# A change to a kernel

A Trainium2 kernel in raw Bass for eight cores. Each change is traced through the code before it is run; then its result is given, and at the end why.

## The inputs

From the reference program:

~~~python
kernel_name = 'mk_recurrent_d1_jaxref_1024_9c03bb'
def setup_inputs(seed: int = 0):
    np.random.seed(seed)
    _w = jnp.asarray
    def _L0_attn_setup():
        import jax, jax.numpy as jnp
        import numpy as np
        EMBED_DIM = 1024
        NUM_HEADS = 16
        HEAD_DIM = EMBED_DIM // NUM_HEADS
        BATCH = 2
        SEQ = 2048
        key = jax.random.key(seed)
        ks = jax.random.split(key, 9)
        f16 = jnp.float16
        def w(k):
            return (jax.random.normal(k, (EMBED_DIM, EMBED_DIM), dtype=jnp.float32) * 0.02).astype(f16)
        def b(k):
            return (jax.random.normal(k, (EMBED_DIM,), dtype=jnp.float32) * 0.02).astype(f16)
        hidden = (jax.random.normal(ks[0], (BATCH, SEQ, EMBED_DIM), dtype=jnp.float32) * 0.5).astype(f16)
        return {'hidden_states': hidden, 'wq': w(ks[1]), 'bq': b(ks[2]), 'wk': w(ks[3]), 'bk': b(ks[4]), 'wv': w(ks[5]), 'bv': b(ks[6]), 'wo': w(ks[7]), 'bo': b(ks[8])}
    _L0_attn_in = _L0_attn_setup()
    def _L0_ffn_setup():
        import jax, jax.numpy as jnp
        import numpy as np
        R = 64
        key = jax.random.key(seed)
        k1, k2, k3 = jax.random.split(key, 3)
        B, S, D_IN, D_OUT = (8, 4096, 1024, 1024)
        x = jax.random.normal(k1, (B, S, D_IN), dtype=jnp.float32)
        weight = jax.random.normal(k2, (D_OUT, D_IN), dtype=jnp.float32) * (1.0 / np.sqrt(D_IN))
        disha = jax.random.normal(k3, (R, D_OUT), dtype=jnp.float32) * 0.01
        return {'x': x, 'weight': weight, 'disha': disha}
    _L0_ffn_in = _L0_ffn_setup()
    _d = {
        "L0_attn_hidden_states": _L0_attn_in["hidden_states"],
        "L0_attn_wq": _L0_attn_in["wq"],
        "L0_attn_bq": _L0_attn_in["bq"],
        "L0_attn_wk": _L0_attn_in["wk"],
        "L0_attn_bk": _L0_attn_in["bk"],
        "L0_attn_wv": _L0_attn_in["wv"],
        "L0_attn_bv": _L0_attn_in["bv"],
        "L0_attn_wo": _L0_attn_in["wo"],
        "L0_attn_bo": _L0_attn_in["bo"],
        "L0_ffn_weight": _L0_ffn_in["weight"],
        "L0_ffn_disha": _L0_ffn_in["disha"],
    }
    _x0 = _d["L0_attn_hidden_states"]
    _d["L0_attn_hidden_states"] = jax.random.normal(jax.random.fold_in(jax.random.key(seed), 1), (8, 2048, 1024), dtype=_x0.dtype)
    del _x0
    return _d
~~~

## The kernel

This version passes the check below. Parts that the changes do not touch are left out, as marked.

~~~python
import numpy as np
import concourse.bass as bass
import concourse.mybir as mybir
from concourse.bass_utils import run_bass_kernel_spmd
from contextlib import ExitStack
F32 = mybir.dt.float32
F16 = mybir.dt.float16
AF = mybir.ActivationFunctionType
ALU = mybir.AluOpType
T, E, H, D = 2048, 1024, 16, 64
NP = 128
NTT = T // NP
ECH = E // NP
NTC = 4
NPAIR = H // 2
MM_US = 0.2155
EXP_SET = "natural_log_exp_and_others"
def batches():
    out, u = [], 0
    for tc in range(NTC):
        for p in range(NPAIR):
            for sc in range(0, 4 * tc + 4, 2):
                out.append((tc, p, [(u + i, sc + i, max(0, sc + i - 4 * tc) * NP) for i in range(2)]))
                u += 2
    return out
def fillers(tc):
    q = []
    n = 4 * (tc + 1)
    for p in range(1, NPAIR):
        q += [("K", tc, p), ("Q", tc, p)]
        if tc < 3:
            if 2 <= p <= 5:
                q.append(("T", n + p - 2))
            if p <= 4:
                q.append(("LN", n + p - 1))
        if tc == 0 and p >= 4:
            q += [("WEFF", 2 * p - 8), ("WEFF", 2 * p - 7)]
        if tc == 1 and p <= 4:
            q += [("WEFF", 2 * p + 6), ("WEFF", 2 * p + 7)]
        if (tc, p) in GATES:
            q.append(("GB",) + GATES[tc, p])
    if tc < 3:
        q += [("V", tt, h) for tt in range(n, n + 4) for h in range(2)]
        q += [("K", tc + 1, 0), ("Q", tc + 1, 0)]
        if (tc, 8) in GATES:
            q.append(("GB",) + GATES[tc, 8])
    else:
        q += [("GB", 14, 15), ("WO",), ("GAP", 40)]
        q += [("O", tt, h) for tt in range(12) for h in range(2)]
    return q
GATES = {(1, 5): (0, 1), (1, 8): (2, 3), (2, 2): (4, 5), (2, 5): (6, 7), (2, 8): (8, 9), (3, 3): (10, 11),
         (3, 7): (12, 13)}
WEIGHT = {"T": 2, "LN": 0, "WEFF": 0, "WO": 0, "GB": 4 * ECH}
BOUNDARY = 16
def weight(w):
    return w[1] if w[0] == "GAP" else WEIGHT.get(w[0], ECH)
def schedule():
    order, due, tiles = [], [], []
    now = [0.0]
    bs = batches()
    def later(us, *token):
        due.append((now[0] + us, len(due), token))
    burst = [False]
    def advance(us):
        now[0] += us
        for d in sorted(x for x in due if x[0] <= now[0]):
            if not (burst[0] and d[2][0] in ("LNR", "LNA", "XL")):
                due.remove(d)
                order.append(d[2])
    def tile(kind, *which):
        n = len(tiles)
        tiles.append((kind,) + which)
        return n
    def evict(n):
        kind = tiles[n][0]
        order.append(("EV", n) + tiles[n])
        if kind == "Q" and tiles[n][1] * 8 + tiles[n][2] + 3 < 32:
            order.append(("WQK", tiles[n][1] * 8 + tiles[n][2] + 3))
        if kind == "V" and tiles[n][1:] == (NTT - 1, 1):
            order.append(("BO",))
        if kind == "O":
            tt, h = tiles[n][1:]
            later(2.5, "ST", tt, h)
            if h == 1 and tt + 2 < 12:
                later(2.5, "XR", tt + 2)
            if (tt, h) == (3, 1):
                order.append(("XF",))
    def whole(kind, *which):
        n = tile(kind, *which)
        if kind == "T":
            order.append(("T", n) + which)
            advance(0.6)
        else:
            order.append(("MM", n, 0, ECH))
            advance(ECH * MM_US)
        evict(n)
    def ln(tt):
        order.append(("LNS", tt))
        later(2.5, "LNR", tt)
        later(4.0, "LNA", tt)
        if tt + 2 < NTT:
            later(5.5, "XL", tt + 2)
    for c in range(3):
        order.append(("WQK", c))
    order += [("LNS", 0), ("LNR", 0), ("LNS", 1), ("LNR", 1), ("LNA", 0)]
    for tt in range(4):
        n = tile("T", tt)
        order.append(("T", n, tt))
        evict(n)
        if tt < 2:
            order += [("LNS", tt + 2), ("LNR", tt + 2)]
        if tt < 3:
            order.append(("LNA", tt + 1))
        for h in range(2):
            whole("V", tt, h)
    for tt in (4, 5):
        order.append(("XL", tt))
    order += [("WL", 0), ("WL", 1)]
    whole("K", 0, 0)
    whole("Q", 0, 0)
    cur = [None, 0]
    def fill(q, count):
        done = 0
        while done < count and (q or cur[0] is not None):
            if cur[0] is None:
                w = q.pop(0)
                if w[0] == "LN":
                    ln(w[1])
                    continue
                if w[0] == "WEFF":
                    order.append(w)
                    if w[1] + 2 < 2 * ECH:
                        order.append(("WL", w[1] + 2))
                    continue
                if w[0] == "WO":
                    order.append(w)
                    continue
                if w[0] == "GAP":
                    done += w[1]
                    continue
                if w[0] == "T":
                    whole(*w)
                    done += 2
                    continue
                if w[0] == "GB":
                    order.append(("SILU",))
                    burst[0] = True
                    for tt in w[1:]:
                        for h in range(2):
                            whole("G", tt, h)
                    burst[0] = False
                    order.append(("EXP",))
                    done += 4 * ECH
                    continue
                cur[0], cur[1] = tile(*w), 0
            n, a = cur
            b = min(ECH, a + count - done)
            order.append(("MM", n, a, b))
            advance((b - a) * MM_US)
            done += b - a
            cur[1] = b
            if b == ECH:
                evict(n)
                cur[0] = None
        return done
    lag = []
    def values(b):
        tc, p, units = bs[b]
        order.append(("PV", b))
        advance(sum(2 * (512 - off) for _, _, off in units) / 2400)
        if units[1][1] == 4 * tc + 3:
            k = tc * 8 + p
            order.append(("LNK", k))
            if k < 31:
                later(2.2, "NRM", k)
            return True
        return False
    xb = [(tt, h) for tt in range(12, 16) for h in range(2)]
    for tc in range(NTC):
        q = fillers(tc)
        total = sum(weight(w) for w in q)
        columns = sum(1024 - u[0][2] - u[1][2] for c, _, u in bs if c == tc)
        seen = emitted = 0
        if tc == 3:
            order += [("XR", 0), ("XR", 1)]
        for b, (c, p, units) in enumerate(bs):
            if c != tc:
                continue
            if units[0][1] == 0:
                while p > 0 and any(w[0] in "KQ" and w[1:] == (tc, p) for w in q):
                    emitted += fill(q, ECH)
                if cur[0] is not None and tiles[cur[0]][0] in "KQ":
                    emitted += fill(q, ECH - cur[1])
            order += [("S", b), ("E", b, 0)]
            n = sum(512 - off for _, _, off in units)
            advance(n / 2400 + 0.2)
            lag.append(b)
            end = len(lag) > 2 and values(lag.pop(0))
            order.append(("E", b, 1))
            if tc == 3 and p >= 6 and units[0][1] % 4 == 2 and xb:
                order.append(("XB",) + xb.pop(0))
            seen += n
            want = max(total * seen // columns - emitted, BOUNDARY if end else 0)
            if want > 0:
                emitted += fill(q, want)
        emitted += fill(q, 10000)
    while lag:
        values(lag.pop(0))
    last = [tile("O", tt, h) for tt in range(12, 16) for h in range(2)]
    for n in last[:6]:
        order.append(("MM", n, 0, ECH - 1))
    order.append(("NRM", 31))
    for n in last[:6]:
        order.append(("MM", n, ECH - 1, ECH))
    for i, n in enumerate(last):
        if i >= 6:
            order.append(("MM", n, 0, ECH))
        order.append(("EV", n) + tiles[n])
        order.append(("ST",) + tiles[n][1:])
    advance(100.0)
    assert not due and not xb
    return order, tiles
def build_program():
    nc = bass.Bass("TRN2", target_bir_lowering=False)
    x_d = nc.dram_tensor("x", [T, E], F16, kind="ExternalInput").ap()
    wqk_d = nc.dram_tensor("wqk", [NPAIR, NP, 2 * ECH * NP], F16, kind="ExternalInput").ap()
    wv_d = nc.dram_tensor("wv", [2, NP, ECH, 512], F16, kind="ExternalInput").ap()
    wo_d = nc.dram_tensor("wo", [NP, ECH, E], F16, kind="ExternalInput").ap()
    wT_d = nc.dram_tensor("wT", [E, E], F32, kind="ExternalInput").ap()
    disha_d = nc.dram_tensor("disha", [64, E], F32, kind="ExternalInput").ap()
    bqk_d = nc.dram_tensor("bqk", [NP, 2 * ECH], F16, kind="ExternalInput").ap()
    bv_d = nc.dram_tensor("bv", [1, E], F16, kind="ExternalInput").ap()
    bo_d = nc.dram_tensor("bo", [1, E], F16, kind="ExternalInput").ap()
    tri_d = nc.dram_tensor("tri", [NP, NP], F16, kind="ExternalInput").ap()
    eye_d = nc.dram_tensor("eye", [NP, NP], F16, kind="ExternalInput").ap()
    out_d = nc.dram_tensor("out", [T, E], F32, kind="ExternalOutput").ap()
    base = (nc.sbuf_base + 31) // 32 * 32
    top = nc.sbuf_top
    used = 0
    def at(name, shape, dtype, off=None):
        nonlocal used
        per = int(np.prod(shape[1:])) * mybir.dt.size(dtype)
        if off is None:
            off = used
            used += (per + 31) // 32 * 32
        assert base + off + per <= top, (name, off, per, top - base)
        return nc.alloc_sbuf_tensor_at(name, shape, dtype, offset=base + off)
    KT = at("KT", [NP, ECH, T], F16)
    Vp = at("Vp", [NP, NTT, NPAIR, 192], F16)
    XG = at("XG", [NP, NTT + 1, ECH, NP], F16)
    o_QA = used
    QA = [at(f"QA{i}", [NP, ECH, 512], F16) for i in range(NTC - 1)]
# ... lines 253 to 255 left out
    wv = at("wv_sb", [NP, 2, ECH, 512], F16)
    wo = at("wo_sb", [NP, ECH, E], F16, o_weff)
    QA.append(at("QA3", [NP, ECH, 512], F16, o_wv))
    esb = [at(f"esb{i}", [NP, 512], F32, o_wv + 8192 + 2048 * i) for i in range(4)]
    o_wqk = used
    wqk = [at(f"wqk{i}", [NP, 2, ECH, NP], F16) for i in range(3)]
    o_PT = used
    PT = [at(f"PT{i}", [NP, 2, 512], F16) for i in range(6)]
    Rb = [at(f"Rb{i}", [NP, 512], F32) for i in range(2)]
    xin = [at(f"xin{i}", [NP, E], F16) for i in range(2)]
    o_xn = used
    xn = at("xn", [NP, E], F16)
    tmp = at("tmp", [NP, 512], F32, o_xn)
    tri = at("tri_sb", [NP, NP], F16)
    eye = at("eye_sb", [NP, NP], F16)
    o_bvo = used
    bvb = at("bvb", [NP, E], F16)
    bob = at("bob", [NP, E], F16, o_bvo)
# ... lines 274 to 288 left out
    ORDER, TILES = schedule()
    BS = batches()
    UNITS = [(u, tc, p, sc, off) for tc, p, units in BS for u, sc, off in units]
    masks = list(np.cumsum([1 if sc >= 4 * tc else 0 for _, tc, _, sc, _ in UNITS]))
    nth, seen = [], {}
    for t in TILES:
        nth.append(seen.get(t[0], 0))
        seen[t[0]] = nth[-1] + 1
    o_nth = {t[1:]: nth[n] for n, t in enumerate(TILES) if t[0] == "O"}
    tile_no = {t: n for n, t in enumerate(TILES)}
    def bank_of(n):
        k = n - (len(TILES) - 8)
        if k < 0 or k >= 6:
            return n % 2
        return (n % 2) if k < 2 else 2 + (k - 2)
    with ExitStack() as ctx:
        e = ctx.enter_context
        PSS = e(nc.psum_tensor("PSS", [NP, 4, 512], F32))
        PSO = e(nc.psum_tensor("PSO", [NP, 2, 512], F32))
        PSF = e(nc.psum_tensor("PSF", [NP, 2, 512], F32))
        sem = lambda n: e(nc.semaphore(n))
        s_eye, s_tri, s_bqk16, s_bv, s_bo, s_d2 = (sem(n) for n in ("s_eye", "s_tri", "s_bqk16", "s_bv", "s_bo", "s_d2"))
        s_wv = [sem(f"s_wv{i}") for i in range(2)]
        s_wo = sem("s_wo")
        s_wqk = [sem(f"s_wqk{i}") for i in range(3)]
        s_wt = [sem(f"s_wt{i}") for i in range(2)]
        s_xf = [sem(f"s_xf{i}") for i in range(4)]
        s_x = [sem(f"s_x{i}") for i in range(2)]
# ... lines 317 to 319 left out
        s_tile = sem("s_tile")
        s_ev = {k: sem(f"s_ev{k}") for k in "TVKQGO"}
        s_s, s_exp, s_mask, s_pv = sem("s_s"), sem("s_exp"), sem("s_mask"), sem("s_pv")
        s_lnl, s_rb, s_nrm = sem("s_lnl"), sem("s_rb"), sem("s_nrm")
        s_mul, s_add, s_addp, s_bog, s_xb = (sem(n) for n in ("s_mul", "s_add", "s_addp", "s_bog", "s_xb"))
        s_out = [sem(f"s_out{i}") for i in range(4)]
        s_outlast = sem("s_outlast")
        block = e(nc.Block())
        def ps(n):
            b = bank_of(n)
            return PSF[:, b, :] if b < 2 else PSS[:, b - 2, :]
        psT = [PSF.ap().bitcast(F16)[:, i, :] for i in range(2)]
        tri2 = bass.AP(tri.ap().tensor, tri.ap().offset, [list(tri.ap().ap[0]), [0, 2], [1, NP]])
        def out_buffer(m):
            return esb[m % 4] if m < 24 else elast[m - 24]
        def keys(tc, ec):
            return XG[:, 4 * tc + 1:4 * tc + 5, ec, :]
        @block.sync
        def sync_program(sp):
            sp.dma_start(out=xfirst[0][:], in_=x_d[0:NP, :]).then_inc(s_xf[0], 16)
            sp.dma_start(out=eye[:], in_=eye_d).then_inc(s_eye, 16)
            for tt in range(1, 3):
                sp.dma_start(out=xfirst[tt][:], in_=x_d[tt * NP:(tt + 1) * NP, :]).then_inc(s_xf[tt], 16)
            sp.dma_start(out=wv[:, 0], in_=wv_d[0]).then_inc(s_wv[0], 16)
            sp.dma_start(out=xfirst[3][:], in_=x_d[3 * NP:4 * NP, :]).then_inc(s_xf[3], 16)
            sp.dma_start(out=bvb[:], in_=bv_d.to_broadcast([NP, E])).then_inc(s_bv, 16)
            sp.dma_start(out=wv[:, 1], in_=wv_d[1]).then_inc(s_wv[1], 16)
            sp.dma_start(out=bqk16[:], in_=bqk_d).then_inc(s_bqk16, 16)
            sp.dma_start(out=tri[:], in_=tri_d).then_inc(s_tri, 16)
            for t in ORDER:
                if t[0] == "WQK":
                    c = t[1]
                    if c >= 3:
                        sp.wait_ge(s_tile, tile_no["Q", (c - 3) // 8, (c - 3) % 8] + 1)
                    sp.dma_start(out=wqk[c % 3][:], in_=wqk_d[c % 8].rearrange(
                        "p (a e o) -> p a e o", a=2, e=ECH)).then_inc(s_wqk[c % 3], 16)
                elif t[0] == "XL" and t[1] >= 4:
                    tt = t[1]
                    if tt >= 6:
                        sp.wait_ge(s_xn, tt - 1)
                    sp.dma_start(out=xin[tt % 2][:], in_=x_d[tt * NP:(tt + 1) * NP, :]).then_inc(s_x[tt % 2], 16)
                elif t[0] == "WL":
                    i, ec, h = t[1], t[1] // 2, t[1] % 2
# ... lines 363 to 369 left out
                elif t[0] == "BO":
                    sp.wait_ge(s_ev["V"], 2 * NTT)
                    sp.dma_start(out=bob[:], in_=bo_d.to_broadcast([NP, E])).then_inc(s_bo, 16)
                elif t[0] == "WO":
                    sp.wait_ge(s_tile, tile_no["G", NTT - 1, 1] + 1)
                    sp.dma_start(out=wo[:], in_=wo_d).then_inc(s_wo, 16)
                elif t[0] == "XR":
# ... lines 377 to 379 left out
                    else:
                        sp.wait_ge(s_add, 2 * tt - 2)
                    sp.dma_start(out=xin[tt % 2][:], in_=x_d[tt * NP:(tt + 1) * NP, :]).then_inc(s_x[tt % 2], 16)
                elif t[0] == "XF":
                    sp.wait_ge(s_tile, tile_no["O", 3, 1] + 1)
                    for i in range(4):
                        sp.dma_start(out=xlast[i][:], in_=x_d[(12 + i) * NP:(13 + i) * NP, :]).then_inc(s_xl, 16)
                elif t[0] == "ST":
                    _, tt, h = t
                    m = o_nth[tt, h]
                    if m >= 24 and m % 2 == 0:
                        sp.wait_ge(s_addp, (m - 24) // 2 + 1)
                    else:
                        sp.wait_ge(s_add, m + 1 if m < 24 else 24 + (m - 24) // 2 + 1)
                    sp.dma_start(out=out_d[tt * NP:(tt + 1) * NP, h * 512:(h + 1) * 512],
                                 in_=out_buffer(m)[:]).then_inc(s_out[m % 4] if m < 24 else s_outlast, 16)
            for i in range(4):
                sp.wait_ge(s_out[i], 16 * len(range(i, 24, 4)))
            sp.wait_ge(s_outlast, 16 * 8)
        @block.tensor
        def tensor_program(pe):
            pe.wait_ge(s_eye, 16)
            def bank_free(n):
                if n >= 2 and bank_of(n) < 2:
                    before = n - 2 if n < len(TILES) - 2 else n - 6
                    pe.wait_ge(s_ev[TILES[before][0]], nth[before] + 1)
            for t in ORDER:
                if t[0] == "T":
                    _, n, tt = t
                    pe.wait_ge(s_xn, tt + 1)
                    bank_free(n)
                    for j in range(ECH):
                        ins = pe.transpose(psT[n % 2][:, j * NP:(j + 1) * NP], xn[:, j * NP:(j + 1) * NP], eye[:])
                    ins.then_inc(s_tile, 1)
                elif t[0] == "MM":
                    _, n, a, b = t
                    kind, i, j = TILES[n]
                    if a == 0:
                        bank_free(n)
                        if kind == "V":
                            pe.wait_ge(s_ev["T"], i + 1)
                            pe.wait_ge(s_wv[j], 16)
                        elif kind in "KQ":
                            pe.wait_ge(s_ev["T"], 4 * i + 4)
                            pe.wait_ge(s_wqk[(8 * i + j) % 3], 16 * ((8 * i + j) // 3 + 1))
                        elif kind == "G":
                            pe.wait_ge(s_weff, 2 * ECH)
                        else:
                            pe.wait_ge(s_nrm, 8 * (i // 4) + 8 - (b < ECH and i >= 12))
                            pe.wait_ge(s_wo, 16)
                            if bank_of(n) >= 2:
                                pe.wait_ge(s_exp, len(UNITS))
                    elif kind == "O" and i >= 12:
                        pe.wait_ge(s_nrm, 32)
                    for ec in range(a, b):
                        if kind == "V":
# ... lines 436 to 445 left out
                    if b == ECH:
                        ins.then_inc(s_tile, 1)
                elif t[0] == "S":
                    tc, p, units = BS[t[1]]
                    if units[0][1] == 0:
                        pe.wait_ge(s_ev["K"], 8 * tc + p + 1)
                        pe.wait_ge(s_ev["Q"], 8 * tc + p + 1)
                    for i, (u, sc, off) in enumerate(units):
                        if u >= 2:
                            pe.wait_ge(s_exp, u - 1)
                        for h in range(2):
                            ins = pe.matmul(PSS[:, 2 * i + h, off:512],
# ... lines 458 to 460 left out
                elif t[0] == "PV":
                    tc, p, units = BS[t[1]]
                    for u, sc, off in units:
                        if sc >= 4 * tc:
                            pe.wait_ge(s_mask, int(masks[u]))
                        else:
                            pe.wait_ge(s_exp, u + 1)
                        if sc == 0 and u > 0:
                            pe.wait_ge(s_nrm, 8 * tc + p)
                        pe.wait_ge(s_ev["V"], 2 * sc + p // 4 + 1)
                        if u == 0:
                            pe.wait_ge(s_ones, 1)
                        first, last = sc == 0, sc == 4 * tc + 3
                        pe.matmul(PSO[:, 0, off:512], Vp[:, sc, p, 0:128], PT[u % 6][:, 0, off:512],
                                  start=first, stop=last)
                        pe.matmul(PSO[:, 1, off:512], Vp[:, sc, p, 64:192], PT[u % 6][:, 1, off:512],
                                  start=first, stop=last).then_inc(s_pv, 1)
        @block.vector
        def vector_program(dve):
            for t in ORDER:
                if t[0] == "LNS":
# ... lines 482 to 485 left out
                    else:
                        x = xin[tt % 2]
                        dve.wait_ge(s_x[tt % 2], 16 * (tt // 2 - 1))
                    if tt >= 2:
                        dve.wait_ge(s_mv, tt - 1)
# ... lines 491 to 496 left out
                elif t[0] == "LNA":
                    tt = t[1]
                    dve.wait_ge(s_rstd, tt + 1)
                    if tt >= 1:
                        dve.wait_ge(s_tile, tile_no["T", tt - 1] + 1)
                    x = xfirst[tt] if tt < 4 else xin[tt % 2]
                    dve.tensor_scalar(xn[:], x[:], mv[tt % 2][:, 0:1], rstd[tt % 2][:],
                                      ALU.subtract, ALU.mult).then_inc(s_xn, 1)
                elif t[0] == "WEFF":
                    ec, h = t[1] // 2, t[1] % 2
# ... lines 507 to 511 left out
                elif t[0] == "EV" and t[2] == "T" and t[3] >= 4:
                    _, n, _, tt = t
                    dve.wait_ge(s_tile, n + 1)
                    dve.tensor_copy(XG[:, tt + 1, :, :].rearrange("p a b -> p (a b)"), psT[n % 2]).then_inc(s_ev["T"], 1)
                elif t[0] == "EV" and t[2] == "V":
                    _, n, _, tt, h = t
                    if tt + h == 0:
                        dve.wait_ge(s_bv, 16)
                    dve.wait_ge(s_tile, n + 1)
                    v = Vp[:, tt, 4 * h:4 * h + 4, :]
                    v = bass.AP(v.tensor, v.offset, [list(v.ap[0]), [192, 4], [128, 2], [1, 64]])
                    dve.tensor_tensor(v, ps(n).rearrange("p (a b c) -> p a b c", a=4, b=2),
                                      bvb[:, h * 512:(h + 1) * 512].rearrange("p (a b c) -> p a b c", a=4, b=2),
                                      ALU.add).then_inc(s_ev["V"], 1)
                elif t[0] == "EV" and t[2] in "KQ":
                    _, n, kind, tc, p = t
                    if kind == "K" and tc + p == 0:
                        dve.wait_ge(s_bqk16, 16)
                        dve.tensor_copy(bqk[:], bqk16[:]).then_inc(s_cst, 1)
                        dve.wait_ge(s_cst, 1)
                    dve.wait_ge(s_tile, n + 1)
                    if kind == "K":
                        dve.tensor_scalar(KT[:, p, tc * 512:(tc + 1) * 512], ps(n), bqk[:, p:p + 1], None,
                                          ALU.add).then_inc(s_ev["K"], 1)
                    else:
                        if tc == 2 and p == 0:
                            dve.wait_ge(s_weff, 2 * ECH)
                        dve.tensor_scalar(QA[tc][:, p, :], ps(n), bqk[:, 8 + p:9 + p], None,
                                          ALU.add).then_inc(s_ev["Q"], 1)
                elif t[0] == "EV" and t[2] == "O":
                    _, n, _, tt, h = t
                    m = nth[n]
                    c = slice(h * 512, (h + 1) * 512)
                    g = XG[:, tt, 4 * h:4 * h + 4, :].rearrange("p a b -> p (a b)")
                    dve.wait_ge(s_tile, n + 1)
                    dve.wait_ge(s_ev["G"], 2 * tt + h + 1)
                    if m < 24:
                        if m == 0:
                            dve.wait_ge(s_bo, 16)
                        else:
                            dve.wait_ge(s_add, m)
                        dve.tensor_tensor(tmp[:], ps(n), bob[:, c], ALU.add).then_inc(s_ev["O"], 1)
                        dve.wait_ge(s_ev["O"], m + 1)
                        dve.tensor_tensor(tmp[:], tmp[:], g, ALU.mult).then_inc(s_mul, 1)
                        dve.wait_ge(s_mul, m + 1)
                        dve.wait_ge(s_x[tt % 2], 16 * (6 + tt // 2 + 1))
                        if m >= 4:
                            dve.wait_ge(s_out[m % 4], 16 * (m // 4))
                        dve.tensor_tensor(esb[m % 4][:], tmp[:], xin[tt % 2][:, c], ALU.add).then_inc(s_add, 1)
                    else:
                        if m == 30:
                            dve.wait_ge(s_addp, 1)
                            dve.wait_ge(s_add, 25)
                        t_m = tlast[(m - 24) % 6]
                        dve.tensor_tensor(t_m[:], ps(n), g, ALU.mult).then_inc(s_ev["O"], 1)
                        if m % 2 == 1:
                            dve.wait_ge(s_ev["O"], m + 1)
                            dve.wait_ge(s_xb, m - 23)
                            dve.tensor_tensor(out_buffer(m)[:], out_buffer(m)[:], t_m[:], ALU.add).then_inc(s_add, 1)
                elif t[0] == "NRM":
                    k = t[1]
                    tc, p = k // 8, k % 8
                    dve.wait_ge(s_rb, k + 1)
                    dve.tensor_tensor(QA[tc][0:64, p, :], PSO[0:64, 0, :], Rb[k % 2][0:64, :], ALU.mult)
                    dve.tensor_tensor(QA[tc][64:128, p, :], PSO[64:128, 1, :], Rb[k % 2][64:128, :],
                                      ALU.mult).then_inc(s_nrm, 1)
        @block.scalar
        def scalar_program(act):
            act.preload_act_table_set(EXP_SET)
            act.wait_ge(s_cst0, 1)
            for t in ORDER:
                if t[0] == "LNR":
                    tt = t[1]
                    act.wait_ge(s_mv, tt + 1)
                    if tt >= 2:
                        act.wait_ge(s_xn, tt - 1)
                    act.activation(lnv[tt % 2][:], mv[tt % 2][:, 1:2], AF.Ln, bias=epsc[:]).then_inc(s_ln, 1)
                    act.wait_ge(s_ln, tt + 1)
                    act.activation(rstd[tt % 2][:], lnv[tt % 2][:], AF.Exp, scale=-0.5).then_inc(s_rstd, 1)
                elif t[0] == "SILU":
                    act.preload_act_table(AF.Silu)
                elif t[0] == "EXP":
                    act.preload_act_table_set(EXP_SET)
                elif t[0] == "EV" and t[2] == "G":
                    _, n, _, tt, h = t
                    act.wait_ge(s_tile, n + 1)
                    g = XG[:, tt, 4 * h:4 * h + 4, :].rearrange("p a b -> p (a b)")
                    act.activation(g, ps(n), AF.Silu).then_inc(s_ev["G"], 1)
                elif t[0] == "EV" and t[2] == "T" and t[3] < 4:
                    _, n, _, tt = t
                    act.wait_ge(s_tile, n + 1)
                    act.activation(XG[:, tt + 1, :, :].rearrange("p a b -> p (a b)"), psT[n % 2],
                                   AF.Copy).then_inc(s_ev["T"], 1)
                elif t[0] == "E":
                    tc, p, units = BS[t[1]]
# ... lines 607 to 612 left out
                elif t[0] == "LNK":
# ... lines 614 to 618 left out
                    R = Rb[k % 2]
                    act.activation(R[0:64, :], PSO[64:128, 0, :], AF.Ln)
                    act.activation(R[64:128, :], PSO[0:64, 1, :], AF.Ln).then_inc(s_lnl, 1)
                    act.wait_ge(s_lnl, k + 1)
                    act.activation(R[:], R[:], AF.Exp, scale=-1.0).then_inc(s_rb, 1)
        @block.gpsimd
        def gpsimd_program(pool):
# ... lines 626 to 629 left out
            for t in ORDER:
                if t[0] == "S":
                    tc, p, units = BS[t[1]]
                    for u, sc, off in units:
                        if sc >= 4 * tc:
                            pool.wait_ge(s_exp, u + 1)
                            a = PT[u % 6][:, :, off:off + NP]
                            pool.tensor_tensor(a, a, tri2, ALU.mult).then_inc(s_mask, 1)
                elif t[0] == "XB":
                    _, tt, h = t
                    m = o_nth[tt, h]
                    c = slice(h * 512, (h + 1) * 512)
                    if m == 24:
                        pool.wait_ge(s_bo, 16)
                        pool.wait_ge(s_xl, 64)
                        pool.wait_ge(s_tile, tile_no["Q", 3, 7] + 1)
                    if m == 30:
                        pool.wait_ge(s_tile, tile_no["O", 7, 1] + 1)
                    pool.wait_ge(s_ev["G"], 2 * tt + h + 1)
                    g = XG[:, tt, 4 * h:4 * h + 4, :].rearrange("p a b -> p (a b)")
                    pool.tensor_tensor(out_buffer(m)[:], bob[:, c], g, ALU.mult).then_inc(s_bog, 1)
                    pool.wait_ge(s_bog, m - 23)
                    pool.tensor_tensor(out_buffer(m)[:], out_buffer(m)[:], xlast[tt - 12][:, c],
                                       ALU.add).then_inc(s_xb, 1)
                elif t[0] == "EV" and t[2] == "O":
                    _, n, _, tt, h = t
                    m = nth[n]
                    if m >= 24 and m % 2 == 0:
                        pool.wait_ge(s_ev["O"], m + 1)
                        pool.tensor_tensor(out_buffer(m)[:], out_buffer(m)[:], tlast[(m - 24) % 6][:],
                                           ALU.add).then_inc(s_addp, 1)
    return nc
def make_inputs(inputs):
    f16 = np.float16
    x = np.asarray(inputs["L0_attn_hidden_states"])
    wq = np.asarray(inputs["L0_attn_wq"])
    wk = np.asarray(inputs["L0_attn_wk"])
    wv = np.asarray(inputs["L0_attn_wv"])
# ... lines 668 to 673 left out
    disha = np.asarray(inputs["L0_ffn_disha"])
    def by_pair(a):
        return a.reshape(NPAIR, NP, ECH, NP).transpose(0, 3, 2, 1)
    def by_row(a):
        return np.ascontiguousarray(a.reshape(E, ECH, NP).transpose(2, 1, 0))
    common = dict(
        wqk=np.ascontiguousarray(np.stack([by_pair(wk), by_pair(wq)], axis=2)).reshape(NPAIR, NP, 2 * ECH * NP),
        wv=np.ascontiguousarray(by_row(wv).reshape(NP, ECH, 2, 512).transpose(2, 0, 1, 3)), wo=by_row(wo),
# ... lines 682 to 689 left out
    return [dict(x=np.ascontiguousarray(x[b]), **common) for b in range(8)]
def kernel(**inputs):
    in_maps = make_inputs(inputs)
    nc = build_program()
    res = run_bass_kernel_spmd(nc, in_maps, core_ids=list(range(8)))
    return np.stack([res.results[b]["out"] for b in range(8)], axis=0)
~~~

## The check

Each version is built for the chip and then run in the instruction-level simulator with its race detector on. The run must end, and the outputs must be finite and agree with the reference within bounds. A version can fail by a data race, a semaphore race, a deadlock, NaN or inf, wrong values, a read of memory that it has not written, or a refusal by the build. The simulator fills memory that was never written with NaN and refuses most reads of bytes that still belong to an earlier tile.

## Change 1, to the kernel above

~~~diff
--- before.py
+++ after.py
@@ -24,43 +24,35 @@
                 u += 2
     return out
 def fillers(tc):
-    q = []
-    n = 4 * (tc + 1)
-    for p in range(1, NPAIR):
-        q += [("K", tc, p), ("Q", tc, p)]
-        if tc < 3:
-            if 2 <= p <= 5:
-                q.append(("T", n + p - 2))
-            if p <= 4:
-                q.append(("LN", n + p - 1))
-        if tc == 0 and p >= 4:
-            q += [("WEFF", 2 * p - 8), ("WEFF", 2 * p - 7)]
-        if tc == 1 and p <= 4:
-            q += [("WEFF", 2 * p + 6), ("WEFF", 2 * p + 7)]
-        if (tc, p) in GATES:
-            q.append(("GB",) + GATES[tc, p])
-    if tc < 3:
-        q += [("V", tt, h) for tt in range(n, n + 4) for h in range(2)]
-        q += [("K", tc + 1, 0), ("Q", tc + 1, 0)]
-        if (tc, 8) in GATES:
-            q.append(("GB",) + GATES[tc, 8])
-    else:
-        q += [("GB", 14, 15), ("WO",), ("GAP", 40)]
-        q += [("O", tt, h) for tt in range(12) for h in range(2)]
+    n = 4 * tc
+    K = [[("K", t, p), ("Q", t, p)] for t in (tc, tc + 1) for p in range(NPAIR)]
+    v0, v1 = ([("V", tt, h) for tt in range(n, n + 4)] for h in range(2))
+    if tc == 3:
+        o = [("O", tt, h) for tt in range(12) for h in range(2)]
+        return [K[2] + K[3], K[4] + K[5], K[6] + K[7] + v1[:1], v1[1:3], v1[3:] + o[:3], o[3:10], o[10:17], o[17:]]
+    q = [K[1] if tc == 0 else v0, K[2] + v1[:1], K[3] + v1[1:2], K[4] + v1[2:], K[5], K[6], K[7], K[8] + K[9]]
+    if tc == 2:
+        v3 = [("V", tt, 0) for tt in range(12, 16)]
+        q = q[:5] + [q[5] + v3[:1], q[6] + v3[1:3], v3[3:] + q[7]]
+    for i in range(4):
+        q[i].append(("LN", n + 4 + i))
+        q[i + 1].append(("T", n + 4 + i))
+    for i in range(16):
+        if i // 2 == 4 * tc + (i // 2) % 4:
+            q[(4 if tc == 0 else 0) + i // 2 % 4].append(("WEFF", i))
     return q
-GATES = {(1, 5): (0, 1), (1, 8): (2, 3), (2, 2): (4, 5), (2, 5): (6, 7), (2, 8): (8, 9), (3, 3): (10, 11),
-         (3, 7): (12, 13)}
-WEIGHT = {"T": 2, "LN": 0, "WEFF": 0, "WO": 0, "GB": 4 * ECH}
-BOUNDARY = 16
+GATES = {(1, 5): (0, 1), (1, 6): (2, 3), (1, 7): (4, 5), (2, 2): (6, 7), (2, 7): (8, 9), (3, 0): (10, 11),
+         (3, 2): (12, 13), (3, 3): (14, 15)}
+WEIGHT = {"T": 2, "LN": 0, "WEFF": 0}
 def weight(w):
-    return w[1] if w[0] == "GAP" else WEIGHT.get(w[0], ECH)
+    return WEIGHT.get(w[0], ECH)
 def schedule():
     order, due, tiles = [], [], []
     now = [0.0]
+    burst = [False]
     bs = batches()
     def later(us, *token):
         due.append((now[0] + us, len(due), token))
-    burst = [False]
     def advance(us):
         now[0] += us
         for d in sorted(x for x in due if x[0] <= now[0]):
@@ -80,9 +72,11 @@
             order.append(("BO",))
         if kind == "O":
             tt, h = tiles[n][1:]
-            later(2.5, "ST", tt, h)
+            wait = max([0.0] + [x[0] - now[0] for x in due if x[2][0] == "NRM"])
+            later(wait, "OM", n, tt, h)
+            later(wait + 2.2, "ST", tt, h)
             if h == 1 and tt + 2 < 12:
-                later(2.5, "XR", tt + 2)
+                later(wait + 2.2, "XR", tt + 2)
             if (tt, h) == (3, 1):
                 order.append(("XF",))
     def whole(kind, *which):
@@ -100,22 +94,17 @@
         later(4.0, "LNA", tt)
         if tt + 2 < NTT:
             later(5.5, "XL", tt + 2)
-    for c in range(3):
-        order.append(("WQK", c))
-    order += [("LNS", 0), ("LNR", 0), ("LNS", 1), ("LNR", 1), ("LNA", 0)]
+    order += [("LNS", 0), ("LNR", 0), ("LNA", 0), ("LNS", 1), ("LNR", 1), ("LNS", 2), ("LNR", 2)]
     for tt in range(4):
-        n = tile("T", tt)
-        order.append(("T", n, tt))
-        evict(n)
-        if tt < 2:
-            order += [("LNS", tt + 2), ("LNR", tt + 2)]
+        whole("T", tt)
         if tt < 3:
             order.append(("LNA", tt + 1))
-        for h in range(2):
-            whole("V", tt, h)
-    for tt in (4, 5):
-        order.append(("XL", tt))
-    order += [("WL", 0), ("WL", 1)]
+        if tt == 0:
+            order += [("LNS", 3), ("LNR", 3)]
+        if tt > 0:
+            whole("V", tt - 1, 0)
+    whole("V", 3, 0)
+    order += [("XL", 4), ("XL", 5), ("WL", 0), ("WL", 1)]
     whole("K", 0, 0)
     whole("Q", 0, 0)
     cur = [None, 0]
@@ -132,25 +121,12 @@
                     if w[1] + 2 < 2 * ECH:
                         order.append(("WL", w[1] + 2))
                     continue
-                if w[0] == "WO":
-                    order.append(w)
-                    continue
-                if w[0] == "GAP":
-                    done += w[1]
-                    continue
                 if w[0] == "T":
+                    for d in sorted(x for x in due if x[2][0] in ("LNR", "LNA") and x[2][1] == w[1]):
+                        due.remove(d)
+                        order.append(d[2])
                     whole(*w)
                     done += 2
-                    continue
-                if w[0] == "GB":
-                    order.append(("SILU",))
-                    burst[0] = True
-                    for tt in w[1:]:
-                        for h in range(2):
-                            whole("G", tt, h)
-                    burst[0] = False
-                    order.append(("EXP",))
-                    done += 4 * ECH
                     continue
                 cur[0], cur[1] = tile(*w), 0
             n, a = cur
@@ -163,6 +139,23 @@
                 evict(n)
                 cur[0] = None
         return done
+    def gate(tts):
+        done = fill([], ECH)
+        order.append(("SILU",))
+        burst[0] = True
+        for tt in tts:
+            for h in range(2):
+                whole("G", tt, h)
+        burst[0] = False
+        order.append(("EXP",))
+        if tts == (14, 15):
+            order.append(("WO",))
+        return done
+    def needed(q, want):
+        done = 0
+        while any(w in q for w in want) or (cur[0] is not None and tiles[cur[0]] in want):
+            done += fill(q, ECH - cur[1] if cur[0] is not None else ECH)
+        return done
     lag = []
     def values(b):
         tc, p, units = bs[b]
@@ -172,52 +165,68 @@
             k = tc * 8 + p
             order.append(("LNK", k))
             if k < 31:
-                later(2.2, "NRM", k)
-            return True
-        return False
+                later(2.3, "NRM", k)
+            return tc, p
+        return None
     xb = [(tt, h) for tt in range(12, 16) for h in range(2)]
+    q, over = [], 0
     for tc in range(NTC):
-        q = fillers(tc)
-        total = sum(weight(w) for w in q)
-        columns = sum(1024 - u[0][2] - u[1][2] for c, _, u in bs if c == tc)
-        seen = emitted = 0
         if tc == 3:
             order += [("XR", 0), ("XR", 1)]
-        for b, (c, p, units) in enumerate(bs):
-            if c != tc:
-                continue
-            if units[0][1] == 0:
-                while p > 0 and any(w[0] in "KQ" and w[1:] == (tc, p) for w in q):
-                    emitted += fill(q, ECH)
-                if cur[0] is not None and tiles[cur[0]][0] in "KQ":
-                    emitted += fill(q, ECH - cur[1])
-            order += [("S", b), ("E", b, 0)]
-            n = sum(512 - off for _, _, off in units)
-            advance(n / 2400 + 0.2)
-            lag.append(b)
-            end = len(lag) > 2 and values(lag.pop(0))
-            order.append(("E", b, 1))
-            if tc == 3 and p >= 6 and units[0][1] % 4 == 2 and xb:
-                order.append(("XB",) + xb.pop(0))
-            seen += n
-            want = max(total * seen // columns - emitted, BOUNDARY if end else 0)
-            if want > 0:
-                emitted += fill(q, want)
-        emitted += fill(q, 10000)
-    while lag:
-        values(lag.pop(0))
+        slots = fillers(tc)
+        for p in range(NPAIR):
+            mine = [b for b, x in enumerate(bs) if x[:2] == (tc, p)]
+            over += needed(q, [("K", tc, p), ("Q", tc, p)])
+            q += slots[p]
+            quota = sum(weight(w) for w in slots[p]) - over
+            act = [sum(0.22 + 2 * (512 - off) * 0.83e-3 for _, _, off in bs[b][2]) for b in mine]
+            own = [sum(3 * (512 - off) / 2400 for _, _, off in bs[b][2]) + 0.2 for b in mine]
+            before = (tc, p - 1) if p else (tc - 1, 7)
+            if before not in GATES and before[0] >= 0:
+                act[1] += 2.0
+            level = (sum(own) + max(quota, 0) * MM_US) / sum(act)
+            share = [max(0.0, level * a - o) / MM_US for a, o in zip(act, own)]
+            scale = max(quota, 0) / sum(share)
+            due_by, emitted = 0.0, 0
+            for i, b in enumerate(mine):
+                units = bs[b][2]
+                order.extend([("S", b), ("E", b, 0)])
+                advance(sum(512 - off for _, _, off in units) / 2400 + 0.2)
+                lag.append(b)
+                end = None
+                if len(lag) > 2:
+                    c, r, old = bs[lag[0]]
+                    for u, sc, _ in old:
+                        emitted += needed(q, [("V", sc, r // 4)])
+                    end = values(lag.pop(0))
+                order.append(("E", b, 1))
+                if tc == 3 and p >= 6 and units[0][1] in ((2, 6, 10, 14) if p == 6 else (0, 2, 6, 8)):
+                    order.append(("XB",) + xb.pop(0))
+                if end in GATES:
+                    emitted += gate(GATES[end])
+                due_by += share[i] * scale
+                want = int(due_by + 0.5) - emitted
+                if want > 0:
+                    emitted += fill(q, want)
+            over = emitted - quota
+    fill(q, 10000)
+    assert not q
     last = [tile("O", tt, h) for tt in range(12, 16) for h in range(2)]
-    for n in last[:6]:
+    values(lag.pop(0))
+    for n in last[:2]:
+        order.append(("MM", n, 0, ECH - 1))
+    values(lag.pop(0))
+    for n in last[2:4]:
         order.append(("MM", n, 0, ECH - 1))
     order.append(("NRM", 31))
-    for n in last[:6]:
+    advance(100.0)
+    for n in last[:4]:
         order.append(("MM", n, ECH - 1, ECH))
     for i, n in enumerate(last):
-        if i >= 6:
+        if i >= 4:
             order.append(("MM", n, 0, ECH))
         order.append(("EV", n) + tiles[n])
         order.append(("ST",) + tiles[n][1:])
-    advance(100.0)
     assert not due and not xb
     return order, tiles
 def build_program():
@@ -263,9 +272,7 @@
     PT = [at(f"PT{i}", [NP, 2, 512], F16) for i in range(6)]
     Rb = [at(f"Rb{i}", [NP, 512], F32) for i in range(2)]
     xin = [at(f"xin{i}", [NP, E], F16) for i in range(2)]
-    o_xn = used
     xn = at("xn", [NP, E], F16)
-    tmp = at("tmp", [NP, 512], F32, o_xn)
     tri = at("tri_sb", [NP, NP], F16)
     eye = at("eye_sb", [NP, NP], F16)
     o_bvo = used
@@ -295,6 +302,8 @@
         nth.append(seen.get(t[0], 0))
         seen[t[0]] = nth[-1] + 1
     o_nth = {t[1:]: nth[n] for n, t in enumerate(TILES) if t[0] == "O"}
+    BY_DVE = [27, 31]
+    BY_POOL = [24, 25, 26, 28, 29, 30]
     tile_no = {t: n for n, t in enumerate(TILES)}
     def bank_of(n):
         k = n - (len(TILES) - 8)
@@ -343,14 +352,17 @@
             sp.dma_start(out=wv[:, 0], in_=wv_d[0]).then_inc(s_wv[0], 16)
             sp.dma_start(out=xfirst[3][:], in_=x_d[3 * NP:4 * NP, :]).then_inc(s_xf[3], 16)
             sp.dma_start(out=bvb[:], in_=bv_d.to_broadcast([NP, E])).then_inc(s_bv, 16)
-            sp.dma_start(out=wv[:, 1], in_=wv_d[1]).then_inc(s_wv[1], 16)
             sp.dma_start(out=bqk16[:], in_=bqk_d).then_inc(s_bqk16, 16)
             sp.dma_start(out=tri[:], in_=tri_d).then_inc(s_tri, 16)
+            for c in range(3):
+                sp.dma_start(out=wqk[c][:], in_=wqk_d[c].rearrange(
+                    "p (a e o) -> p a e o", a=2, e=ECH)).then_inc(s_wqk[c], 16)
+                if c == 1:
+                    sp.dma_start(out=wv[:, 1], in_=wv_d[1]).then_inc(s_wv[1], 16)
             for t in ORDER:
                 if t[0] == "WQK":
                     c = t[1]
-                    if c >= 3:
-                        sp.wait_ge(s_tile, tile_no["Q", (c - 3) // 8, (c - 3) % 8] + 1)
+                    sp.wait_ge(s_tile, tile_no["Q", (c - 3) // 8, (c - 3) % 8] + 1)
                     sp.dma_start(out=wqk[c % 3][:], in_=wqk_d[c % 8].rearrange(
                         "p (a e o) -> p a e o", a=2, e=ECH)).then_inc(s_wqk[c % 3], 16)
                 elif t[0] == "XL" and t[1] >= 4:
@@ -387,10 +399,12 @@
                 elif t[0] == "ST":
                     _, tt, h = t
                     m = o_nth[tt, h]
-                    if m >= 24 and m % 2 == 0:
-                        sp.wait_ge(s_addp, (m - 24) // 2 + 1)
+                    if m < 24:
+                        sp.wait_ge(s_add, m + 1)
+                    elif m in BY_DVE:
+                        sp.wait_ge(s_add, 24 + BY_DVE.index(m) + 1)
                     else:
-                        sp.wait_ge(s_add, m + 1 if m < 24 else 24 + (m - 24) // 2 + 1)
+                        sp.wait_ge(s_addp, BY_POOL.index(m) + 1)
                     sp.dma_start(out=out_d[tt * NP:(tt + 1) * NP, h * 512:(h + 1) * 512],
                                  in_=out_buffer(m)[:]).then_inc(s_out[m % 4] if m < 24 else s_outlast, 16)
             for i in range(4):
@@ -425,7 +439,7 @@
                         elif kind == "G":
                             pe.wait_ge(s_weff, 2 * ECH)
                         else:
-                            pe.wait_ge(s_nrm, 8 * (i // 4) + 8 - (b < ECH and i >= 12))
+                            pe.wait_ge(s_nrm, 8 * (i // 4) + 8 - (b < ECH))
                             pe.wait_ge(s_wo, 16)
                             if bank_of(n) >= 2:
                                 pe.wait_ge(s_exp, len(UNITS))
@@ -467,7 +481,7 @@
                             pe.wait_ge(s_exp, u + 1)
                         if sc == 0 and u > 0:
                             pe.wait_ge(s_nrm, 8 * tc + p)
-                        pe.wait_ge(s_ev["V"], 2 * sc + p // 4 + 1)
+                        pe.wait_ge(s_ev["V"], nth[tile_no["V", sc, p // 4]] + 1)
                         if u == 0:
                             pe.wait_ge(s_ones, 1)
                         first, last = sc == 0, sc == 4 * tc + 3
@@ -548,26 +562,28 @@
                     if m < 24:
                         if m == 0:
                             dve.wait_ge(s_bo, 16)
-                        else:
-                            dve.wait_ge(s_add, m)
-                        dve.tensor_tensor(tmp[:], ps(n), bob[:, c], ALU.add).then_inc(s_ev["O"], 1)
-                        dve.wait_ge(s_ev["O"], m + 1)
-                        dve.tensor_tensor(tmp[:], tmp[:], g, ALU.mult).then_inc(s_mul, 1)
-                        dve.wait_ge(s_mul, m + 1)
-                        dve.wait_ge(s_x[tt % 2], 16 * (6 + tt // 2 + 1))
                         if m >= 4:
                             dve.wait_ge(s_out[m % 4], 16 * (m // 4))
-                        dve.tensor_tensor(esb[m % 4][:], tmp[:], xin[tt % 2][:, c], ALU.add).then_inc(s_add, 1)
+                        dve.tensor_tensor(esb[m % 4][:], ps(n), bob[:, c], ALU.add).then_inc(s_ev["O"], 1)
                     else:
                         if m == 30:
-                            dve.wait_ge(s_addp, 1)
-                            dve.wait_ge(s_add, 25)
+                            dve.wait_ge(s_addp, 2)
                         t_m = tlast[(m - 24) % 6]
                         dve.tensor_tensor(t_m[:], ps(n), g, ALU.mult).then_inc(s_ev["O"], 1)
-                        if m % 2 == 1:
+                        if m in BY_DVE:
                             dve.wait_ge(s_ev["O"], m + 1)
                             dve.wait_ge(s_xb, m - 23)
                             dve.tensor_tensor(out_buffer(m)[:], out_buffer(m)[:], t_m[:], ALU.add).then_inc(s_add, 1)
+                elif t[0] == "OM":
+                    _, n, tt, h = t
+                    m = nth[n]
+                    c = slice(h * 512, (h + 1) * 512)
+                    g = XG[:, tt, 4 * h:4 * h + 4, :].rearrange("p a b -> p (a b)")
+                    dve.wait_ge(s_ev["O"], m + 1)
+                    dve.tensor_tensor(esb[m % 4][:], esb[m % 4][:], g, ALU.mult).then_inc(s_mul, 1)
+                    dve.wait_ge(s_mul, m + 1)
+                    dve.wait_ge(s_x[tt % 2], 16 * (6 + tt // 2 + 1))
+                    dve.tensor_tensor(esb[m % 4][:], esb[m % 4][:], xin[tt % 2][:, c], ALU.add).then_inc(s_add, 1)
                 elif t[0] == "NRM":
                     k = t[1]
                     tc, p = k // 8, k % 8
@@ -654,7 +670,7 @@
                 elif t[0] == "EV" and t[2] == "O":
                     _, n, _, tt, h = t
                     m = nth[n]
-                    if m >= 24 and m % 2 == 0:
+                    if m in BY_POOL:
                         pool.wait_ge(s_ev["O"], m + 1)
                         pool.tensor_tensor(out_buffer(m)[:], out_buffer(m)[:], tlast[(m - 24) % 6][:],
                                            ALU.add).then_inc(s_addp, 1)
~~~

### Trace

1. Hunks in order.
 - `fillers`: new per-pair slots; V split by half, K/Q two tiles ahead at tc ends, gate bursts out of the queue.
 - `GATES`, `WEIGHT`: new burst positions; `BOUNDARY` gone.
 - `evict`: O tiles get a delayed `OM` token; `ST` and `XR` move with it.
 - Prologue: T, LN and V(tt,0) reordered; WQK 0..2 issued before the sp loop.
 - `fill`, `gate`, `needed`: T forces its LNR/LNA; bursts come after a PV.
 - Main loop: per-batch shares, NRM delay 2.3.
 - Tail: last O tiles started in two pairs.
 - `tmp` removed; `esb` is now computed in place.
 - `BY_DVE`/`BY_POOL` split s_add and s_addp.
 - PE: s_nrm threshold for O, s_ev["V"] threshold by `nth`.

2. Does the V threshold count correctly? s_ev["V"] is raised only by DVE, in tile order, and `nth[tile_no["V", sc, p // 4]] + 1` is that tile's position. The tile must precede the PV in PE order. V(0..3,0) sit in the prologue; V(0..3,1) in slots 1 to 3 of tc 0, used from pair 4. V(4..7,0) are slot 0 of tc 1, and `needed(q, [("V", sc, r // 4)])` pulls them before the PV. V(12..15,0) sit in tc 2 slots 5 to 7, after T(15) in slot 4. V(12..15,1) sit in tc 3 slots 2 to 4, used by pair 4's diagonal. The order holds.

3. Are shared bytes overwritten early? QA3 occupies 8192 bytes at `o_wv`, which is wv[:,0]. Its first write, Q(3,0), is in tc 2 slot 7 after V(15,0), since that slot is `v3[3:] + q[7]`; the eviction waits s_tile for a later PE tile. `esb` covers wv[:,1]; its first write is O(0,0) in slot 4 after V(15,1), again behind s_tile. bob over bvb is closed by `sp.wait_ge(s_ev["V"], 2 * NTT)`.

4. G(tt) writes XG slot tt, which holds the transpose of tile tt-1. G(12,13), after (3,2), overwrites tiles 11 and 12. K and Q up to pair 7 and V(12,1) are in slots 0 to 2, issued by the end of pair 2; the burst comes at pair 3, i=1. G(14,15) overwrites tiles 13 and 14; V(13,1) and V(14,1) are slot 3, and the burst comes at pair 4, i=1. G(8,9) needs K/Q(2,*) and V(8,1), done by the end of tc 2. The G eviction's s_tile wait covers all earlier PE tiles. G's own reading lines are left out.

5. Can an O tile reach PE before its wo load? sp issues WO after G(15,1). At pair 4, quota 32 gives i=0 a share near 4.3 matmuls, so 4 matmuls of V(15,1). At i=1, `gate` first runs `fill([], ECH)`, which ends V(15,1) without starting O. O(0,0) follows WO, so no cycle forms.

6. With BOUNDARY gone, can NRM be queued on DVE behind an eviction whose tile lies after a PV that waits for that NRM? That would deadlock. The PV of the next pair comes at i=2 (or the next pair's i=0 in tc 0), after LNK at i=1. The danger needs under 2.3 us of modelled time between LNK and that eviction.
 - tc 1, p=5: quota 16, act sum 9.28 with the extra 2.0, own sum 4.96, level 0.906; shares 2.1, 10.5, 2.0, 1.4. Fill at i=1 is 11 matmuls, 2.37 us.
 - tc 2, p=4: quota 18, level 0.87, i=1 share 9.85, about 2.1 us; the next S adds 0.63 before the PV.
 - tc 0, p=5: share at i=1 is about 2.7 us.
 - Pairs after a gate get four G tiles, 6.9 us.
NRM precedes the PV in each of these.

7. Can two OM tokens swap? OM waits `s_mul, m + 1`, so a swap would stop DVE. Two O tiles 1.72 us apart can both be held to one NRM time T. `wait` is T minus now with close values, so the subtraction is exact and both land on T. Ties go to the list length: with ST and XR of an older tile pending, lengths are 3 and 3, and then the token's smaller n wins. Otherwise the first is shorter. OM stays in order.

8. The `esb` chain: the EV waits `s_out[m % 4]` at 16*(m//4), writes and raises s_ev["O"]; OM waits m+1, multiplies, waits s_mul m+1, waits s_x, adds. The store waits s_add m+1. For m=7, ST(3) is due at most 4.5 us after O tile 3, within four tiles' 6.9 us. XR(tt) waits s_add 2*tt-2, the count after both adds of tile tt-2. The lines for XR(0) and XR(1) are left out.

9. The O wait `- (b < ECH)` now also loosens rows under 12, with no later wait. For i=11 it is 23; PE has already passed PV(3,0), which waits s_nrm 24. Closed. For i>=12 the last chunk waits 32.

10. Tail: last[0:2] take PSF banks after O(11,*) evictions; last[2:4] take PSS banks 0 and 1 behind `s_exp, len(UNITS)`; last[4:6] take PSS banks 2 and 3 behind the same wait, whole. NRM 31 precedes every last EV, and LNK 31 precedes it. PE completes last tiles in n order, so s_tile counts stay right. Tiles 6 and 7 wait n-6.

11. tlast[0] and tlast[1] are rewritten at m=30 and 31; their readers m=24 and 25 are the first two of BY_POOL, so `s_addp, 2` covers both. s_add reaches 25 at m=27 and 26 at m=31, matching ST. Pool's adds for 25 and 29 follow its XB adds; for 25, XB waits on later s_bog counts close it. For 29, later s_bog waits do so too. XB count is 4+4=8; m=30 waits O(7,1), index 15, inside slot 6.

12. LN chain: LN(i) is in slot i and T(i) in slot i+1, so LNA order is kept; the T branch forces a held LNR/LNA. In the prologue LNA(0) precedes LNS(2), and LNA(1) precedes LNS(3), so mv and rstd reuse on DVE keeps its order; part of LNS is left out. All 16 WEFF come before gate (1,5) and before Q(2,0). Removing `tmp` drops only a view over xn; a left-out use of `o_xn` cannot be checked.

13. No fault follows from the printed lines. The riskiest new access is G's overwrite of XG tiles whose V half 1 is deferred, closed by slot order and `act.wait_ge(s_tile, n + 1)`; next is the NRM position, closed by the `act[1] += 2.0` share. The forecast is a pass, with a schedule-order deadlock as the main remaining danger.

Verdict before the run: it passes the check (chance of passing: 77 in 100).

### Result

The version passed the check. It also gave the right result on a Trainium2 chip.

## Why change 1 passed

A near version deadlocked:

~~~text
DeadlockException: Deadlock detected!
simulate(): machine quiescent with 5 timeline(s) still parked — deadlock:
  Core 0: PE waits for DVE, DVE waits for PE.
  Core 0: PE is stuck at I-525 (EventSemaphore, just before kernel.py:421): s_xn (Sem128) is 4 and must be >= 5. DVE I-4639 (TensorScalarPtr, kernel.py:512) would add 1, but comes 4 instructions after I-4635, where DVE is stuck; 11 more instructions would add to it.
  Core 0: DVE is stuck at I-4635 (EventSemaphore, just before kernel.py:524): s_tile (Sem130) is 13 and must be >= 14. PE I-534 (Matmult, kernel.py:421) would add 1, but comes 9 instructions after I-525, where PE is stuck; 162 more instructions would add to it.
[cut]
~~~

From that version to this one:

~~~diff
--- before.py
+++ after.py
@@ -30,10 +30,12 @@
     if tc == 3:
         o = [("O", tt, h) for tt in range(12) for h in range(2)]
-        return [v0 + K[2][:1], K[2][1:] + K[3] + K[4][:1], K[4][1:] + K[5] + K[6] + K[7] + v1[:1], v1[1:3],
-                v1[3:] + o[:4], o[4:11], o[11:18], o[18:]]
+        return [K[2] + K[3], K[4] + K[5], K[6] + K[7] + v1[:1], v1[1:3], v1[3:] + o[:3], o[3:10], o[10:17], o[17:]]
     q = [K[1] if tc == 0 else v0, K[2] + v1[:1], K[3] + v1[1:2], K[4] + v1[2:], K[5], K[6], K[7], K[8] + K[9]]
+    if tc == 2:
+        v3 = [("V", tt, 0) for tt in range(12, 16)]
+        q = q[:5] + [q[5] + v3[:1], q[6] + v3[1:3], v3[3:] + q[7]]
     for i in range(4):
         q[i].append(("LN", n + 4 + i))
-        q[i + 1].insert(1, ("T", n + 4 + i))
+        q[i + 1].append(("T", n + 4 + i))
     for i in range(16):
         if i // 2 == 4 * tc + (i // 2) % 4:
@@ -121,4 +123,7 @@
                     continue
                 if w[0] == "T":
+                    for d in sorted(x for x in due if x[2][0] in ("LNR", "LNA") and x[2][1] == w[1]):
+                        due.remove(d)
+                        order.append(d[2])
                     whole(*w)
                     done += 2
~~~

Easiest place to break: the order of T(tt) and LNA(tt). PE starts T with `pe.wait_ge(s_xn, tt + 1)`, which only LNA(tt) on DVE raises. DVE runs its queue in order, and T's own eviction waits `dve.wait_ge(s_tile, n + 1)`. LNA is a delayed token (`later(4.0, "LNA", tt)`), so it must enter ORDER before that eviction.

The near version put T with `insert(1, ...)`, right after one K tile: 8 matmuls, 1.72 us, plus any attention steps between. The message fits T(4). The prologue makes tiles 0 to 9, K and Q of pair 1 are 10 and 11, K of pair 2 is 12, T(4) is 13. PE needs s_xn 5, and I-534 is the last of its 8 transposes. DVE waits for s_tile 14, T(4)'s own eviction; LNA(4), I-4639, sits directly behind it.

Here the T branch moves any pending LNR and LNA of that tile into `order` before `whole(*w)`, and `append` puts 24 matmuls, 5.17 us, ahead of T(4). The old kernel had no forced release; 16 filler matmuls, 3.45 us, plus attention work between LN and T gave it the time.

The rule comes from the code's waits, in-order issue and the message.

The trace in hindsight. The forecast was right. Step 12 decided it: "the T branch forces a held LNR/LNA" is the line the near version lacks, though the step did not run the circle of waits, and step 13 ranked G's overwrite and NRM above it. The pass settles the NRM spacing of step 6 and the order of OM tokens in step 7 for this schedule; step 7's list lengths were asserted rather than enumerated. Step 3 also closed a place that the first hunk moved: the near version issued V(12..15,0) after Q(3,0), whose QA3 overlays wv[:,0]; a fault there is likely but not run. Left-out lines bear on steps 4, 8 and 12.

To carry over. When a generated schedule delays a producer by modelled time and moves its consumer, check that the producer enters its in-order engine's queue before that engine's wait on the consumer's result, and look for code that forces this rather than for enough modelled time.
